# A change to a kernel

A Trainium2 kernel in raw Bass. Each change is traced through the code before it is run; then its result is given, and at the end why.

## The inputs

From the reference program:

~~~python
kernel_name = 'mk_macaron_d1_jaxref_r8_9bcf20'
~~~

The reference program's inputs, by name, type and shape:

~~~text
L0_attn_X: float32 [8, 256, 256]
L0_attn_W_in: float32 [256, 768]
L0_attn_b_in: float32 [768]
L0_attn_W_out: float32 [256, 256]
L0_attn_b_out: float32 [256]
L0_attn_gamma: float32 [256]
L0_attn_beta: float32 [256]
L0_ffn_router_weight: float32 [16, 256]
L0_ffn_router_bias: float32 [16]
L0_ffn_gate_up_proj: float32 [16, 256, 512]
L0_ffn_gate_up_proj_bias: float32 [16, 512]
L0_ffn_down_proj: float32 [16, 256, 256]
L0_ffn_down_proj_bias: float32 [16, 256]
~~~

## The kernel

This version passes the check below. Parts that the changes do not touch are left out, as marked.

~~~python
from contextlib import ExitStack
import numpy as np
import concourse.bass as bass
from concourse import mybir
ALU = mybir.AluOpType
ACT = mybir.ActivationFunctionType
F32 = mybir.dt.float32
F16 = mybir.dt.float16
BF16 = mybir.dt.bfloat16
I32 = mybir.dt.int32
U32 = mybir.dt.uint32
AX_X = mybir.AxisListType.X
P = 128
BATCH, SEQ, D = 8, 256, 256
TOKENS = BATCH * SEQ
NT = TOKENS // P
GT = 4
NG = NT // GT
C = D // P
EXPERTS, TOP_K = 16, 4
HID = 256
GU = 2 * HID
UNROLL = 4
YL = 4
LATE = 2
TILES = TOKENS * TOP_K // P + EXPERTS - 1
LONG = 2 * UNROLL
TILES = -(-TILES // LONG) * LONG
ROT = D // 2
HALF = ROT // 2
LIMIT, ALPHA = 7.0, 1.702
EPS = 1e-5
BW = GU + D
OUT_BANKS = (7, 5, 6, 7)
BROWS = 3 * (EXPERTS + 1)
BCOL = (EXPERTS + 1) * BW // P
WE = C * GU + C * D
WB = EXPERTS // NG
GRAMS = WB * WE // P
GRAMS_AT = 2
SUMS_AT = GRAMS_AT + GRAMS // 2
LO_AT = SUMS_AT + 12
BEFORE_STORES = (3, 5, 8, 10)
POOL_E = WB - 1
STEP_E = 2
H_SCALE = 256.0
XBUF = 3
CONST = {}
for _n, _w in (("ident", P), ("iota", EXPERTS), ("seg", EXPERTS * NT), ("tid1", NT), ("part128", 1), ("emask", EXPERTS + 1),
               ("spare1", TILES), ("cos", 2 * ROT), ("sin", 2 * ROT)):
    CONST[_n] = (sum(w for _, w in CONST.values()), _w)
CONST_W = sum(w for _, w in CONST.values())
PW = {"rw": (0, C * EXPERTS), "gamma": (C * EXPERTS, C), "beta": (C * EXPERTS + C, C), "bq": (C * EXPERTS + 2 * C, C)}
PW_W = C * EXPERTS + 3 * C
T_LIM, T_NLIM, T_S, T_ALPHA, T_HID, T_Y, T_W = range(7)
def macaron_kernel(nc, x, consts, consts16, rbias, pweights, w_in, w_out, w_exp, bias, out):
    x_v = x.rearrange("(i p) d -> p i d", p=P)
    out_v = out.rearrange("(i p) d -> p i d", p=P)
    xn_dram = nc.dram_tensor("xn_dram", [TOKENS, 2 * D], F16, kind="Internal").ap()
    y_dram = nc.dram_tensor("y_dram", [TOP_K * TOKENS + TILES * P, D], F32, kind="Internal").ap()
    y_v = y_dram[0:TOP_K * TOKENS, :].rearrange("(k i p) d -> p k i d", k=TOP_K, p=P)
    bias_dram = [nc.dram_tensor(f"bias_dram{w}", [3, (EXPERTS + 1) * w], BF16, kind="Internal").ap()
                 for w in (GU, D)]
    xn_v = xn_dram.rearrange("(i p) d -> p i d", p=P)
    with ExitStack() as ctx:
        def sb(name, shape, dt=F32):
            return ctx.enter_context(nc.sbuf_tensor(name, shape, dt))
        def sem(name):
            return ctx.enter_context(nc.semaphore(name))
        bank = [ctx.enter_context(nc.psum_tensor(f"bank{n}", [P, 512], F32)) for n in range(8)]
        wexp = sb("wexp", [P, EXPERTS, WE])
        w16 = wexp[:, :, :].bitcast(F16)
        biases = sb("biases", [P, BW], BF16)
        pick = sb("pick", [P, EXPERTS + 2], BF16)
        bkv, bout = biases[:, 0:2 * D], biases[:, 2 * D:BW]
        X = sb("X", [P, NT, D])
        xnT = sb("xnT", [P, 2, C, GT * P])
        win = sb("win", [P, C, 3 * D])
        wout = sb("wout", [P, C, D])
        cst = sb("cst", [P, CONST_W])
        rb = sb("rb", [P, EXPERTS])
        pw = sb("pw", [P, PW_W])
        xn = sb("xn", [P, XBUF, GT, D])
        xs = sb("xs", [P, 2, GT, 2 * D], F16)
        onesb = sb("onesb", [P, P], BF16)
        cst16 = sb("cst16", [P, 3 * P], F16)
        lowm, iota16, ident16 = cst16[:, 0:P], cst16[:, P:2 * P], cst16[:, 2 * P:3 * P]
        wdiag = sb("wdiag", [P, WB, P])
        wsq = sb("wsq", [P, EXPERTS])
        wtot = sb("wtot", [P, EXPERTS])
        wint = sb("wint", [P, 3, EXPERTS], I32)
        wscale = sb("wscale", [P, EXPERTS])
        winv = sb("winv", [P, EXPERTS])
        table = sb("table", [P, EXPERTS, T_W])
        cols = sb("cols", [P, 4, T_W])
        epsc = sb("epsc", [P, 1])
        stats = sb("stats", [P, 3, GT, 6])
        mv = sb("mv", [P, 3, GT, 2])
        rstd = sb("rstd", [P, 3, GT])
        tops = sb("tops", [P, NT, 8])
        wk = sb("wk", [P, NT, TOP_K])
        gidx = sb("gidx", [P, TILES], U32)
        sidx = sb("sidx", [P, TILES], U32)
        etile = sb("etile", [1, P], I32)
        gcol = sb("gcol", [P, UNROLL], U32)
        scol = sb("scol", [P, UNROLL], U32)
        WORK = 24 * 256
        work = sb("work", [P, WORK])
        def wk_area(at, *shape):
            n = int(np.prod(shape))
            names = "abc"[:len(shape)]
            v = work[:, at:at + n]
            if len(shape) == 1:
                return v
            return v.rearrange(f"p ({' '.join(names)}) -> p {' '.join(names)}",
                               **{names[i]: shape[i] for i in range(len(shape))})
        xg = wk_area(0, 4 * D).bitcast(F16).rearrange("p (u d) -> p u d", u=4)
        yb = wk_area(4 * D, 4, D)
        xT = wk_area(8 * D, 2 * D).bitcast(F16).rearrange("p (b h c n) -> p b h c n", b=2, h=2, c=C)
        hT = wk_area(10 * D, 2 * D).bitcast(F16).rearrange("p (b h c n) -> p b h c n", b=2, h=2, c=C)
        gate = wk_area(12 * D, 2, D)
        up = wk_area(14 * D, 2, D)
        prod = wk_area(16 * D, 2, D)
        sig = wk_area(18 * D, 2, D)
        hid = wk_area(20 * D, 2, D)
        yc = wk_area(0, 2, TOP_K, D)
        yl = wk_area(0, YL, TOP_K, D)
        logits = sb("logits", [P, NT, EXPERTS])
        topi = sb("topi", [P, NT, 8], U32)
        topif = wk_area(256, NT, TOP_K)
        hot = wk_area(512, TOP_K, EXPERTS, NT)
        hot2 = wk_area(1536, 2, EXPERTS * NT)
        mask = wk_area(2048, EXPERTS * NT // 2).bitcast(F16)
        pre = wk_area(2304, EXPERTS * NT // 2).bitcast(F16)
        posall = wk_area(2560, EXPERTS, NT)
        hotpos = wk_area(2816, TOP_K, EXPERTS, NT)
        pos = wk_area(3840, TOP_K * NT)
        jf = wk_area(3904, TOP_K * NT)
        sf = wk_area(3968, TOP_K * NT)
        posi = wk_area(4032, TOP_K * NT).bitcast(I32)
        ji = wk_area(4096, TOP_K * NT).bitcast(I32)
        cnti = wk_area(4160, EXPERTS).bitcast(I32)
        nt128 = wk_area(4176, EXPERTS).bitcast(I32)
        tend = wk_area(4192, EXPERTS)
        base = wk_area(4208, EXPERTS)
        ecmp = wk_area(4224, EXPERTS)
        ecol = wk_area(4240, 1)
        wsum = wk_area(448, NT)
        wrec = wk_area(464, NT)
        codes = wk_area(4244, TOP_K, TILES)
        csum = wk_area(4564, TILES)
        ksum = wk_area(4644, TILES)
        ppres = wk_area(4724, TILES)
        RING = 8
        slot_hot = wk_area(4804, RING * P // 2).bitcast(F16).rearrange("p (r s) -> p r s", r=RING)
        tile_hot = wk_area(4804 + RING * P // 2, RING * TILES // 2).bitcast(F16).rearrange("p (r s) -> p r s", r=RING)
        kv = wk_area(2048, GT, 2 * D)
        rot = wk_area(4096, 2, ROT)
        rots = wk_area(4352, 2, 2 * ROT)
        kvprod = wk_area(4864, GT, D)
        junk = wk_area(5888, D)
        att_buf = sb("att_buf", [P, 2 * C * D + C * GT * P])
        aw = att_buf[:, 0:2 * C * D].rearrange("p (b c d) -> p b c d", b=2, c=C)
        qT = att_buf[:, 2 * C * D:].rearrange("p (c n) -> p c n", c=C)
        raw_places = [wexp[:, e + STEP_E, :] for e in range(EXPERTS - STEP_E)]
        raw_places += [att_buf[:, 0:WE], win[:, :, :].rearrange("p c n -> p (c n)")]
        ones32 = wk_area(0, P)
        ssq = sb("ssq", [P, GT, 2])
        nrm = sb("nrm", [P, GT, 2])
        rkv = sb("rkv", [P, GT])
        amix = sb("amix", [P, 2, C])
        BIAS_AT = WORK - 9 * BCOL // 2
        bsrc = wk_area(BIAS_AT, BCOL)
        bres = wk_area(BIAS_AT + BCOL, BCOL)
        bres2 = wk_area(BIAS_AT + 2 * BCOL, BCOL)
        bpart = wk_area(BIAS_AT + 3 * BCOL, 3 * BCOL // 2).bitcast(BF16).rearrange("p (n j) -> p n j", n=3)
        def const(name):
            at, w = CONST[name]
            return cst[:, at:at + w]
        def experts_into_registers(numbers, engine):
            _, values = nc.values_load_multi_w_load_instructions(
                numbers, engines=[engine], min_val=0, max_val=EXPERTS - 1,
                skip_runtime_bounds_check_because="the routing bounds them by EXPERTS - 1")
            return values
        def sums_bank(g):
            return bank[7] if g < NG - 1 else bank[0]
        def turned(b):
            return bank[b][:, 0:D].bitcast(F16)
        def pwt(name):
            at, w = PW[name]
            return pw[:, at:at + w]
        rw = pwt("rw").rearrange("p (c e) -> p c e", c=C)
        const_in, pw_in, attw_in = map(
            sem, ("const_in", "pw_in", "attw_in"))
        w_loaded = [sem(f"w_loaded{b}") for b in range(NG)]
        table_set, bias_split, bias_stored, bias_rows, ones_set = map(
            sem, ("table_set", "bias_split", "bias_stored", "bias_rows", "ones_set"))
        w_grams, w_diag, w_sums, w_scales, w_hi, w_scaled, w_lo, w_lo_dve = map(
            sem, ("w_grams", "w_diag", "w_sums", "w_scales", "w_hi", "w_scaled", "w_lo", "w_lo_dve"))
        x_in = [sem(f"x_in{g}") for g in range(NG)]
        dve_step = sem("dve_step")
        out_stored = sem("out_stored")
        def signals(tag, names, **lists):
            one = {n: sem(f"{tag}_{n}") for n in names.split()}
            one.update({n: [sem(f"{tag}_{n}{m}") for m in range(count)] for n, count in lists.items()})
            return one
        FFN = ("var std xn xn_ps xnT logit_ps logit wexp_in wexp pre cnt_ps hot slot_hot tile_hot place_ps cols gcol scol ecol etile_ps "
               "etile gidx sidx xhi xlo xt_ps xt tcols gu_ps gate up prod sig hid ht_ps hid_hi hid_lo y_ps y")
        ffn = [signals(f"ffn{f}", FFN + (" combined", " combined tile_hot_pool")[f], xn_stored=2, gathered=UNROLL, scattered=UNROLL,
                       y_back=(2, YL)[f])
               for f in range(2)]
        att = signals("att", "var std xin xn xn_ps xnT kv_ps kv ssq norm rots xsum kvpass kvprod rkv a_ps amix aw q_ps qT o_ps x2")
        block = ctx.enter_context(nc.Block())
        @block.sync
        def _(sp):
            sp.dma_start(cst[:, :], consts).then_inc(const_in, 16)
            sp.dma_start(cst16[:, :], consts16).then_inc(const_in, 16)
            for g in range(NG):
                sp.dma_start(X[:, g * GT:(g + 1) * GT, :], x_v[:, g * GT:(g + 1) * GT, :]).then_inc(x_in[g], 16)
            sp.dma_start(pw[:, :], pweights).then_inc(pw_in, 16)
            sp.dma_start(rb[:, :], rbias.partition_broadcast(P)).then_inc(pw_in, 16)
            sp.dma_start(bsrc, bias).then_inc(pw_in, 16)
            for e in range(EXPERTS):
                sp.dma_start(raw_places[e], w_exp[:, e, :]).then_inc(w_loaded[e // WB], 16)
                if e in BEFORE_STORES:
                    g = BEFORE_STORES.index(e)
                    sp.wait_ge(ffn[0]["xn_stored"][g % 2], 16 * (g // 2 + 1))
            sp.wait_ge(w_hi, EXPERTS)
            sp.wait_ge(w_lo_dve, NG)
            sp.dma_start(win[:, :, :], w_in).then_inc(attw_in, 16)
            sp.dma_start(wout[:, :, :], w_out).then_inc(attw_in, 16)
            for f in range(2):
                ring, buf = ((2, yc), (YL, yl))[f]
                for u in range(UNROLL):
                    sp.wait_ge(ffn[f]["scattered"][u], 16 * TILES // UNROLL)
                for i in range(NT):
                    if i >= ring:
                        sp.wait_ge(ffn[f]["combined"], i - ring + 1)
                    sp.dma_start(buf[:, i % ring], y_v[:, :, i, :]).then_inc(ffn[f]["y_back"][i % ring], 16)
            for i in range(NT):
                sp.wait_ge(ffn[1]["combined"], i + 1)
                sp.dma_start(out_v[:, i, :], X[:, i, :]).then_inc(out_stored, 16)
            sp.wait_ge(out_stored, 16 * NT)
        @block.gpsimd
        def _(pool):
            nc.gpsimd.memset(onesb[:, :], 1.0).then_inc(ones_set, 1)
            nc.gpsimd.memset(epsc[:, :], EPS).then_inc(ones_set, 1)
            nc.gpsimd.memset(ones32, 1.0).then_inc(ones_set, 1)
            nc.gpsimd.memset(biases[:, :], 0.0).then_inc(ones_set, 1)
            def split_lo(s, g, xb):
                pool.wait_ge(s["xhi"], g + 1)
                nc.gpsimd.tensor_tensor(xs[:, g % 2, :, D:2 * D], xn[:, xb], xs[:, g % 2, :, 0:D],
                                        ALU.subtract).then_inc(s["xlo"], 1)
            def weights_lo(g):
                for e in range(g * WB, g * WB + POOL_E):
                    pool.wait_ge(w_scaled, g * POOL_E + e % WB + 1)
                    nc.gpsimd.tensor_tensor(w16[:, e, WE:2 * WE], raw_places[e], w16[:, e, 0:WE],
                                            ALU.subtract).then_inc(w_lo, 1)
            def tile_hots(s):
                pool.wait_ge(const_in, 32)
                pool.wait_ge(s["hot"], 1)
                for n in range(2, TOP_K * NT, 3):
                    if n >= RING:
                        pool.wait_ge(s["place_ps"], n - RING + 1)
                    nc.gpsimd.tensor_scalar(tile_hot[:, n % RING, :], iota16[:, 0:TILES], jf[:, n:n + 1],
                                            const("tid1")[:, n % NT:n % NT + 1], ALU.is_equal,
                                            ALU.mult).then_inc(s["tile_hot_pool"], 1)
            def tile(s, j, u, lo):
                if lo + UNROLL < TILES:
                    pool.wait_ge(s["xt_ps"], j + 1)
                    gather(s, j + UNROLL, u)
                if lo >= LATE:
                    scatter(s, j - LATE, (u - LATE) % UNROLL, lo - LATE)
            def copy_cols(s, dst, src, signal, count):
                nc.gpsimd.tensor_copy(dst, src).then_inc(signal, 1)
                pool.wait_ge(signal, count)
                pool.sem_inc(s["cols"], 1)
            def gather(s, j, u):
                copy_cols(s, gcol[:, u:u + 1], gidx[:, bass.ds(j, 1)], s["gcol"], j + 1)
                nc.gpsimd.indirect_dma_start(
                    out=xg[:, u, :], out_offset=None, in_=xn_dram,
                    in_offset=bass.IndirectOffsetOnAxis(ap=gcol[:, u:u + 1], axis=0)).then_inc(s["gathered"][u], 16)
            def scatter(s, j, u, lo):
                if lo >= UNROLL:
                    pool.wait_ge(s["scattered"][u], 4 * j - 4 * u)
                pool.wait_ge(s["y"], j + 1)
                copy_cols(s, scol[:, u:u + 1], sidx[:, bass.ds(j, 1)], s["scol"], j + 1)
                nc.gpsimd.indirect_dma_start(
                    out=y_dram, out_offset=bass.IndirectOffsetOnAxis(ap=scol[:, u:u + 1], axis=0),
                    in_=yb[:, u, :], in_offset=None).then_inc(s["scattered"][u], 16)
            def bias_parts_to_rows():
                pool.wait_ge(bias_split, 1)
                sides = ((0, GU), (GU, D))
                for dram, (at, w) in zip(bias_dram, sides):
                    nc.gpsimd.dma_start(dram.rearrange("n (p j) -> p n j", p=P),
                                        bpart[:, :, BCOL * at // BW:BCOL * (at + w) // BW]).then_inc(bias_stored, 16)
                pool.wait_ge(bias_stored, 32)
                pool.wait_ge(ones_set, 4)
                for dram, (at, w) in zip(bias_dram, sides):
                    nc.gpsimd.dma_start(biases[0:BROWS, at:at + w],
                                        dram.rearrange("n (e w) -> (n e) w", w=w)).then_inc(bias_rows, 16)
            def attention(s, front):
                for g in range(NG + 1):
                    for t in range(GT):
# ... lines 305 to 313 left out
                        nc.gpsimd.tensor_tensor(rots[:, n % 2, :].rearrange("p (m d) -> p m d", m=2),
                                                k_and_v[:, :, 0:ROT], sin, ALU.mult).then_inc(s["rots"], 1)
                        if t == 0 and g >= 2:
                            pool.wait_ge(s["a_ps"], g - 1)
                        nc.gpsimd.tensor_tensor(kvprod[:, t, ROT:D], k_and_v[:, 0, ROT:D], k_and_v[:, 1, ROT:D],
# ... lines 319 to 328 left out
            for f in range(2):
                s = ffn[f]
                if f == 1:
                    attention(att, s)
                    tile_hots(s)
                else:
                    split_lo(s, 0, 0)
                    bias_parts_to_rows()
                    for g in range(1, NG):
                        split_lo(s, g, g % XBUF)
                    for g in range(NG):
                        weights_lo(g)
                pool.wait_ge(s["gidx"], 1)
                pool.wait_ge(s["sidx"], 1)
# ... lines 343 to 356 left out
        def _(act):
            act.wait_ge(ones_set, 3)
            def std_of(s, count, b):
                act.wait_ge(s["var"], count)
                nc.scalar.activation(rstd[:, b, :], mv[:, b, :, 1], ACT.Sqrt, bias=epsc[:, 0:1]).then_inc(s["std"], 1)
            def split_hi(s, g, xb):
                act.wait_ge(s["xn"], g + 1)
                if g >= 2:
                    act.wait_ge(s["xn_stored"][g % 2], 16 * (g // 2))
                nc.scalar.activation(xs[:, g % 2, :, 0:D], xn[:, xb], ACT.Copy).then_inc(s["xhi"], 1)
            def store_xn(s, g):
                act.wait_ge(s["xlo"], g + 1)
                nc.scalar.dma_start(xn_v[:, g * GT:(g + 1) * GT, :], xs[:, g % 2]).then_inc(s["xn_stored"][g % 2], 16)
            def weights_hi(g):
                act.wait_ge(w_scales, g + 1)
                for e in range(g * WB, (g + 1) * WB):
                    b, n = divmod(e - STEP_E, WB)
                    if e >= STEP_E and n < POOL_E:
                        act.wait_ge(w_lo, b * POOL_E + n + 1)
                    elif e >= STEP_E:
# ... lines 377 to 383 left out
            def take_xnT(s, g, b, tb):
                for c in range(C):
                    act.wait_ge(s["xn_ps"], C * g + c + 1)
                    nc.scalar.activation(xnT[:, tb, c, :], bank[b + c][:, :], ACT.Copy).then_inc(s["xnT"], 1)
# ... lines 388 to 401 left out
            def weights_exp(s):
                act.wait_ge(s["wexp_in"], 1)
                nc.scalar.activation(wk[:, :, :], wk[:, :, :], ACT.Exp).then_inc(s["wexp"], 1)
# ... lines 405 to 417 left out
            def take_xt(s, j, u, lo, e):
                act.wait_ge(s["xt_ps"], j + 1)
                if lo >= 2:
                    act.wait_ge(s["gu_ps"], j - 1)
                nc.scalar.activation(xT[:, u % 2].rearrange("p h c n -> p (h c n)"), turned(u % 2),
                                     ACT.Copy).then_inc(s["xt"], 1)
                if lo >= 4:
                    act.wait_ge(s["hid"], j - 3)
                    act.wait_ge(s["y"], j - 3)
                nc.scalar.activation(cols[:, u, :], table[:, bass.ds(e, 1), :].rearrange("p o n -> p (o n)"),
                                     ACT.Copy).then_inc(s["tcols"], 1)
            def hidden_hi(s, j, b, lo):
                act.wait_ge(s["ht_ps"], j + 1)
                if lo >= 2:
                    act.wait_ge(s["y_ps"], j - 1)
                nc.scalar.activation(hT[:, b, 0].rearrange("p c n -> p (c n)"), bank[4 + b][:, 0:D],
                                     ACT.Copy).then_inc(s["hid_hi"], 1)
            def take_y(s, j, u, lo):
                act.wait_ge(s["y_ps"], j + 1)
                act.wait_ge(s["tcols"], j + 1)
                if lo >= 4:
                    act.wait_ge(s["scattered"][u], 4 * j - 4 * u)
                nc.scalar.activation(yb[:, u], bank[6 + u % 2][:, 0:D], ACT.Copy,
                                     scale=cols[:, u, T_Y:T_Y + 1]).then_inc(s["y"], 1)
            def tile_loop(s):
                act.wait_ge(s["etile"], 1)
                act.wait_ge(table_set, 1)
                def experts_of(j, count):
                    return experts_into_registers(etile[0:1, bass.ds(j, count)], mybir.EngineType.Activation)
                e = experts_of(0, LONG + 1)
                take_xt(s, 0, 0, 0, e[0])
# ... lines 449 to 455 left out
                for u in range(LONG):
                    j = TILES - LONG + u
                    tile(s, j, u, u < LONG - 1, True, True, j, e[u + 1] if u < LONG - 1 else None)
                hidden_hi(s, TILES - 1, 1, TILES - 1)
                take_y(s, TILES - 2, 2, TILES - 2)
                take_y(s, TILES - 1, 3, TILES - 1)
            def take_kv(s, g, t):
# ... lines 463 to 467 left out
                nc.scalar.activation(kv[:, t, :], bank[2 + n % 2][:, :], ACT.Copy).then_inc(s["kv"], 1)
                if t == 0 and g >= 1:
                    act.wait_ge(s["norm"], g)
                for m in range(2):
# ... lines 472 to 475 left out
            def attention(s, front):
                for g in range(NG + 1):
                    if g < NG:
                        std_of(s, 2 * g + 1, 0)
                        std_of(s, 2 * g + 2, 1)
                        if g >= 1:
                            act.wait_ge(s["q_ps"], C * g)
                        if g >= 1:
                            std_of(front, g, 2)
                        for c in range(C):
                            act.wait_ge(s["xn_ps"], C * g + c + 1)
                            nc.scalar.activation(xnT[:, 0, c, :], bank[c][:, :], ACT.Identity,
                                                 bias=pwt("beta")[:, c:c + 1],
                                                 scale=pwt("gamma")[:, c:c + 1]).then_inc(s["xnT"], 1)
                        for t in range(GT):
                            take_kv(s, g, t)
                    else:
                        std_of(front, g, 2)
                    if g >= 2:
                        store_xn(front, g - 2)
                    if g >= 1:
                        split_hi(front, g - 1, 2)
                        if g >= 2:
                            act.wait_ge(front["logit_ps"], g - 1)
                        take_xnT(front, g - 1, 0, 1)
                    if g < NG:
                        act.wait_ge(s["ssq"], 2 * GT * (g + 1))
                        if g >= 1:
                            act.wait_ge(s["rkv"], g)
                        nc.scalar.activation(nrm[:, :, :], ssq[:, :, :], ACT.Sqrt).then_inc(s["norm"], 1)
                        for c in range(C):
                            act.wait_ge(s["q_ps"], C * g + c + 1)
                            if g >= 1:
                                act.wait_ge(s["o_ps"], GT * g)
                            nc.scalar.activation(qT[:, c, :], bank[5 + c][:, :], ACT.Identity,
                                                 bias=pwt("bq")[:, c:c + 1]).then_inc(s["qT"], 1)
                store_xn(front, NG - 1)
            act.wait_ge(pw_in, 48)
            ffn_front(ffn[0])
            tile_loop(ffn[0])
            attention(att, ffn[1])
            weights_exp(ffn[1])
            tile_loop(ffn[1])
        @block.tensor
        def _(pe):
            ident = const("ident")
            def group_transposes(s, g, b, xb):
                for c in range(C):
                    for t in range(GT):
                        mm = nc.tensor.transpose(bank[b + c][:, t * P:(t + 1) * P],
                                                 xn[:, xb, t, c * P:(c + 1) * P], ident)
                    mm.then_inc(s["xn_ps"], 1)
            def router(s, g, b, tb):
                pe.wait_ge(s["xnT"], C * (g + 1))
                for t in range(GT):
                    for c in range(C):
                        mm = nc.tensor.matmul(bank[b][:, t * EXPERTS:(t + 1) * EXPERTS],
                                              xnT[:, tb, c, t * P:(t + 1) * P], rw[:, c, :],
                                              start=(c == 0), stop=(c == C - 1))
                mm.then_inc(s["logit_ps"], 1)
            def ffn_front(s):
                for g in range(NG):
                    pe.wait_ge(s["xn"], g + 1)
                    if g >= 2:
                        pe.wait_ge(s["xnT"], C * (g - 1))
                    group_transposes(s, g, C * (g % 2), g % XBUF)
                    if g >= 2:
                        pe.wait_ge(s["logit"], g - 1)
                    if g == NG - 1:
                        sum_partitions(0)
                    router(s, g, 4 + g % 2, g % 2)
                    for k in range(GRAMS * g // (NG - 1), GRAMS * (g + 1) // (NG - 1) if g < NG - 1 else 0):
                        gram(0, k)
            def gram(g, k):
                e, b = divmod(k, WE // P)
                if k == 0:
                    pe.wait_ge(w_loaded[g], 16 * WB)
                    if g >= 1:
                        pe.wait_ge(w_scales, g)
                block = raw_places[g * WB + e].bitcast(BF16).rearrange("p (b n two) -> p b n two", n=P,
                                                                      two=2)[:, b, :, 1]
                mm = nc.tensor.matmul(sums_bank(g)[:, e * P:(e + 1) * P], block, block,
                                      start=(b == 0), stop=(b == WE // P - 1))
                if k == GRAMS - 1:
                    mm.then_inc(w_grams, 1)
            def sum_partitions(g):
                pe.wait_ge(w_diag, g + 1)
                pe.wait_ge(ones_set, 3)
                nc.tensor.matmul(sums_bank(g)[:, 0:WB], ones32, wsq[:, g * WB:(g + 1) * WB],
                                 start=True, stop=True).then_inc(w_sums, 1)
            def weights_norms(g):
                for k in range(GRAMS):
                    gram(g, k)
                sum_partitions(g)
            def routing(s, first):
                if first:
                    weights_norms(1)
                pe.wait_ge(s["pre"], 1)
                nc.tensor.matmul(bank[6][:, 0:EXPERTS * NT], onesb[:, :], pre, start=True, stop=False)
                nc.tensor.matmul(bank[6][:, 0:EXPERTS * NT], lowm, mask, start=False, stop=True)
                nc.tensor.matmul(bank[6][:, EXPERTS * NT:EXPERTS * NT + EXPERTS], onesb[:, :],
                                 pre.rearrange("p (e i) -> p e i", e=EXPERTS)[:, :, NT - 1],
                                 start=True, stop=True).then_inc(s["cnt_ps"], 1)
                if first:
                    weights_norms(2)
                pe.wait_ge(s["ecol"], 1)
                nc.tensor.matmul(bank[6][0:1, 0:P], ecol, ident, start=True, stop=True).then_inc(s["etile_ps"], 1)
                for n in range(TOP_K * NT):
                    if first and GRAMS_AT <= n < SUMS_AT:
                        gram(3, 2 * (n - GRAMS_AT))
                        gram(3, 2 * (n - GRAMS_AT) + 1)
                    if first and n == SUMS_AT:
                        sum_partitions(3)
                    pe.wait_ge(s["slot_hot"], n + 1)
                    if first:
                        pe.wait_ge(s["tile_hot"], n + 1)
                    elif n % 3 == 2:
                        pe.wait_ge(s["tile_hot_pool"], n // 3 + 1)
                    else:
                        pe.wait_ge(s["tile_hot"], n - n // 3 + 1)
                    k, i = divmod(n, NT)
                    nc.tensor.matmul(bank[7][:, k * TILES:(k + 1) * TILES], slot_hot[:, n % RING, :],
                                     tile_hot[:, n % RING, :], start=(i == 0),
                                     stop=(i == NT - 1)).then_inc(s["place_ps"], 1)
            def turn_x(s, j, u, lo):
                pe.wait_ge(s["gathered"][u], 4 * j - 4 * u + 16)
                if lo >= 2:
                    pe.wait_ge(s["xt"], j - 1)
                for c in range(2 * C):
                    mm = nc.tensor.transpose(turned(u % 2)[:, c * P:(c + 1) * P], xg[:, u, c * P:(c + 1) * P], ident16)
                mm.then_inc(s["xt_ps"], 1)
            def expert(w, e, at, n):
                return w16[:, bass.ds(e, 1), w * WE + at:w * WE + at + n].rearrange("p o n -> p (o n)")
            PARTS = ((0, 0), (0, 1), (1, 0))
            def bias_product(acc, e, at, w):
                nc.tensor.matmul(acc, pick[:, bass.ds(e, 1)].to_broadcast([P, P]), biases[:, at:at + w],
                                 start=True, stop=False)
            def gate_up(s, j, b, lo, e):
                if lo >= 2:
                    pe.wait_ge(s["up"], j - 1)
                acc = bank[2 + b][:, :]
                bias_product(acc, e, 0, GU)
                pe.wait_ge(s["xt"], j + 1)
                for c in range(C):
                    for x, w in PARTS:
                        mm = nc.tensor.matmul(acc, xT[:, b, x, c, :], expert(w, e, c * GU, GU),
                                              start=False, stop=(c == C - 1 and (x, w) == PARTS[-1]))
                mm.then_inc(s["gu_ps"], 1)
            def turn_h(s, j, b, lo):
                pe.wait_ge(s["hid"], j + 1)
                if lo >= 2:
                    pe.wait_ge(s["hid_lo"], j - 1)
                for c in range(C):
                    mm = nc.tensor.transpose(bank[4 + b][:, c * P:(c + 1) * P], hid[:, b, c * P:(c + 1) * P], ident)
                mm.then_inc(s["ht_ps"], 1)
            def down(s, j, b, lo, e):
                if lo >= 2:
                    pe.wait_ge(s["y"], j - 1)
                acc = bank[6 + b][:, 0:D]
                bias_product(acc, e, GU, D)
                pe.wait_ge(s["hid_lo"], j + 1)
                for c in range(C):
                    for h, w in PARTS:
                        mm = nc.tensor.matmul(acc, hT[:, b, h, c, :], expert(w, e, C * GU + c * D, D),
                                              start=False, stop=(c == C - 1 and (h, w) == PARTS[-1]))
                mm.then_inc(s["y_ps"], 1)
            def tile(s, j, u, nxt, prv, prv2, lo, e, e2):
                if nxt:
                    turn_x(s, j + 1, (u + 1) % UNROLL, lo + 1)
                gate_up(s, j, u % 2, lo, e)
                if prv:
                    turn_h(s, j - 1, (u + 1) % 2, lo - 1)
                if prv2:
                    down(s, j - 2, u % 2, lo - 2, e2)
            def experts_of(j, count):
                return experts_into_registers(etile[0:1, bass.ds(j, count)], mybir.EngineType.PE)
            def tile_loop(s, first):
                pe.wait_ge(s["etile"], 1)
                if first:
                    pe.wait_ge(w_lo, NG * POOL_E)
                    pe.wait_ge(w_lo_dve, NG)
# ... lines 657 to 660 left out
                for u in range(LONG):
                    tile(s, u, u, True, u >= 1, u >= 2, u, e[u], e[u - 2] if u >= 2 else None)
                with pe.Fori(LONG, TILES - 2 * LONG + 1, LONG) as j0:
                    e = experts_of(j0 - 2, LONG + 2)
# ... lines 665 to 673 left out
            def mix(s, g):
                pe.wait_ge(s["rkv"], g + 1)
                pe.wait_ge(s["kvprod"], GT * (g + 1))
                pe.wait_ge(s["kvpass"], GT * (g + 1))
                for b in range(2):
                    for c in range(C):
                        for h in range(2):
                            t = 2 * b + h
                            mm = nc.tensor.matmul(bank[4][:, 2 * b + c:2 * b + c + 1],
                                                  kvprod[:, t, c * P:(c + 1) * P], rkv[:, t:t + 1],
                                                  start=(h == 0), stop=(h == 1))
                mm.then_inc(s["a_ps"], 1)
            def project(s, g):
                for t in range(GT):
# ... lines 688 to 690 left out
                    if t == 0:
                        pe.wait_ge(s["qT"], C * (g + 1))
                    if t == 0 and g >= 1:
                        pe.wait_ge(s["x2"], n)
                    elif t == GT - 1:
# ... lines 696 to 702 left out
            def keys_values(s, g):
                pe.wait_ge(s["xnT"], C * (g + 1))
                for t in range(GT):
                    n = g * GT + t
                    if n >= 2:
                        pe.wait_ge(s["kv"], n - 1)
                        pe.wait_ge(s["ssq"], 2 * (n - 1))
                    nc.tensor.matmul(bank[2 + n % 2][:, :], pick[:, EXPERTS:EXPERTS + 1].to_broadcast([P, P]), bkv, start=True, stop=False)
                    for c in range(C):
                        mm = nc.tensor.matmul(bank[2 + n % 2][:, :], xnT[:, 0, c, t * P:(t + 1) * P],
                                              win[:, c, D:3 * D], start=False, stop=(c == C - 1))
                    mm.then_inc(s["kv_ps"], 1)
            def queries(s, g):
                if g >= 1:
                    pe.wait_ge(s["x2"], GT * g)
                for m in range(C):
                    if g >= 1:
                        pe.wait_ge(s["qT"], C * (g - 1) + m + 1)
                    for c in range(C):
                        mm = nc.tensor.matmul(bank[5 + m][:, :], win[:, c, m * P:(m + 1) * P], xnT[:, 0, c, :],
                                              start=(c == 0), stop=(c == C - 1))
                    mm.then_inc(s["q_ps"], 1)
# ... lines 725 to 760 left out
        def _(dve):
            done = [0]
            V = nc.vector
            def step(ins):
                done[0] += 1
                ins.then_inc(dve_step, 1)
                return done[0]
            def settled(n=None):
                dve.wait_ge(dve_step, done[0] if n is None else n)
            def aggregate(s, b):
                settled()
                for t in range(GT):
                    m = V.bn_aggr(mv[:, b, t, :], stats[:, b, t, :])
                    if t < GT - 1:
                        step(m)
                    else:
                        m.then_inc(s["var"], 1)
            def normalise(s, b, count, src, dst, signal):
                dve.wait_ge(s["std"], count)
                step(V.reciprocal(rstd[:, b, :], rstd[:, b, :]))
                dve.wait_ge(s["var"], count)
                settled()
                for t in range(GT):
                    m = V.tensor_scalar(dst(t), src(t), mv[:, b, t, 0:1], rstd[:, b, t:t + 1],
                                        ALU.subtract, ALU.mult)
                    if t == GT - 1:
                        m.then_inc(signal, 1)
                    else:
                        step(m)
            def top4(s, g, b):
                dve.wait_ge(s["logit_ps"], g + 1)
                V.tensor_tensor(logits[:, g * GT:(g + 1) * GT, :],
                                bank[b][:, 0:GT * EXPERTS].rearrange("p (t e) -> p t e", e=EXPERTS),
                                rb[:, :].unsqueeze(1).to_broadcast([P, GT, EXPERTS]),
                                ALU.add).then_inc(s["logit"], 1)
                dve.wait_ge(s["logit"], g + 1)
                for t in range(g * GT, (g + 1) * GT):
                    step(V.max(tops[:, t, :], logits[:, t, :]))
                settled()
                for t in range(g * GT, (g + 1) * GT):
                    step(V.max_index(topi[:, t, :], tops[:, t, :], logits[:, t, :]))
            def ffn_front(s):
                def stats_of(g):
                    dve.wait_ge(x_in[g], 16)
                    for t in range(GT):
                        step(V.bn_stats(stats[:, g % 2, t, :], X[:, g * GT + t, :]))
                    aggregate(s, g % 2)
                stats_of(0)
                for g in range(NG):
# ... lines 810 to 816 left out
                    if g >= 1:
                        top4(s, g - 1, 4 + (g - 1) % 2)
                scales(0)
                top4(s, NG - 1, 4 + (NG - 1) % 2)
            def scales(g):
                a, b = g * WB, (g + 1) * WB
                dve.wait_ge(w_grams, g + 1)
                if g >= 1:
                    settled()
                step(V.tensor_tensor(wdiag[:, :, :], sums_bank(g)[:, :].rearrange("p (e n) -> p e n", e=WB),
                                     const("ident").unsqueeze(1).to_broadcast([P, WB, P]), ALU.mult))
                settled()
                V.tensor_reduce(wsq[:, a:b], wdiag[:, :, :], AX_X, ALU.add).then_inc(w_diag, 1)
                dve.wait_ge(w_sums, g + 1)
                step(V.tensor_copy(wtot[:, a:b], sums_bank(g)[:, 0:WB]))
                settled()
                step(V.tensor_scalar(wint[:, 0, a:b], wtot[:, a:b].bitcast(I32), 23, None, ALU.logical_shift_right))
                settled()
                step(V.tensor_scalar(wint[:, 1, a:b], wint[:, 0, a:b], 1.0, None, ALU.add))
                settled()
                step(V.tensor_scalar(wint[:, 2, a:b], wint[:, 1, a:b], 1, None, ALU.logical_shift_right))
                settled()
                step(V.tensor_scalar(wint[:, 0, a:b], wint[:, 2, a:b], 38.0, -1.0, ALU.max, ALU.mult))
                step(V.tensor_scalar(wint[:, 1, a:b], wint[:, 2, a:b], 38.0, 49.0, ALU.max, ALU.add))
                settled()
                step(V.tensor_scalar(wint[:, 2, a:b], wint[:, 0, a:b], 205.0, None, ALU.add))
                step(V.tensor_scalar(winv[:, a:b].bitcast(I32), wint[:, 1, a:b], 23, None, ALU.logical_shift_left))
                settled()
                V.tensor_scalar(wscale[:, a:b].bitcast(I32), wint[:, 2, a:b], 23, None,
                                ALU.logical_shift_left).then_inc(w_scales, 1)
            def weights_lo(g):
                e = (g + 1) * WB - 1
                dve.wait_ge(w_hi, e + 1)
                V.scalar_tensor_tensor(w16[:, e, WE:2 * WE], raw_places[e], wscale[:, e:e + 1], w16[:, e, 0:WE],
                                       ALU.mult, ALU.subtract).then_inc(w_lo_dve, 1)
            def make_table():
                dve.wait_ge(w_scales, NG)
                settled()
                for k, src, factor in ((T_LIM, wscale, LIMIT), (T_NLIM, wscale, -LIMIT), (T_S, wscale, 1.0),
                                       (T_ALPHA, winv, ALPHA), (T_Y, winv, 1 / H_SCALE)):
                    step(V.tensor_scalar(table[:, :, k], src[:, :], factor, None, ALU.mult))
                step(V.scalar_tensor_tensor(table[:, :, T_HID], winv[:, :], H_SCALE, winv[:, :], ALU.mult,
                                            ALU.mult))
                for at, factor in ((EXPERTS, 1.0), (EXPERTS + 1, 1 / H_SCALE)):
                    step(V.tensor_scalar(pick[:, at:at + 1], const("emask")[:, EXPERTS:EXPERTS + 1], factor, None,
                                         ALU.mult))
                V.tensor_tensor(pick[:, 0:EXPERTS], const("emask")[:, 0:EXPERTS], wscale[:, :],
                                ALU.mult).then_inc(table_set, 1)
            def split_biases():
                outputs = bsrc[:, BCOL * GU // BW:BCOL]
                step(V.tensor_scalar(outputs, outputs, H_SCALE, None, ALU.mult))
                settled()
                step(V.tensor_copy(bpart[:, 0, :], bsrc))
                settled()
                step(V.tensor_tensor(bres, bsrc, bpart[:, 0, :], ALU.subtract))
                settled()
                step(V.tensor_copy(bpart[:, 1, :], bres))
                settled()
                step(V.tensor_tensor(bres2, bres, bpart[:, 1, :], ALU.subtract))
                settled()
                V.tensor_copy(bpart[:, 2, :], bres2).then_inc(bias_split, 1)
            def routing(s, first):
                settled()
                step(V.tensor_copy(topif[:, :, :], topi[:, :, 0:TOP_K]))
                V.tensor_tensor(wk[:, :, :], tops[:, :, 0:TOP_K],
                                tops[:, :, 0:1].to_broadcast([P, NT, TOP_K]), ALU.subtract).then_inc(s["wexp_in"], 1)
                settled()
                step(V.tensor_tensor(hot[:, :, :, :],
                                     const("iota").unsqueeze(1).unsqueeze(3)
                                     .to_broadcast([P, TOP_K, EXPERTS, NT]),
                                     topif.rearrange("p i k -> p k i").unsqueeze(2)
                                     .to_broadcast([P, TOP_K, EXPERTS, NT]), ALU.is_equal))
                settled()
                flat = hot.rearrange("p k e i -> p k (e i)")
                step(V.tensor_tensor(hot2, flat[:, 0:2, :], flat[:, 2:4, :], ALU.add))
                settled()
                step(V.tensor_tensor(mask, hot2[:, 0, :], hot2[:, 1, :], ALU.add))
                settled()
                V.tensor_tensor_scan(pre, const("seg"), mask, 0.0, ALU.mult, ALU.add).then_inc(s["pre"], 1)
                if first:
                    scales(1)
                    weights_lo(0)
                dve.wait_ge(s["cnt_ps"], 1)
                step(V.tensor_scalar(cnti, bank[6][:, EXPERTS * NT:EXPERTS * NT + EXPERTS], float(P - 1), None, ALU.add))
                settled()
                step(V.tensor_scalar(nt128, cnti, 7, 7, ALU.logical_shift_right, ALU.logical_shift_left))
                settled()
                step(V.tensor_tensor_scan(tend, onesb[:, 0:EXPERTS], nt128, 0.0, ALU.mult, ALU.add))
                settled()
                step(V.tensor_tensor(base, tend, nt128, ALU.subtract))
                settled()
                step(V.tensor_tensor(posall[:, :, :],
                                     bank[6][:, 0:EXPERTS * NT].rearrange("p (e i) -> p e i", e=EXPERTS),
                                     base.unsqueeze(2).to_broadcast([P, EXPERTS, NT]), ALU.add))
                settled()
                step(V.tensor_tensor(hotpos.rearrange("p k e i -> p k (e i)"), flat,
                                     posall.rearrange("p e i -> p (e i)").unsqueeze(1)
                                     .to_broadcast([P, TOP_K, EXPERTS * NT]), ALU.mult))
                step(V.tensor_scalar(ecmp, tend, const("part128"), None, ALU.is_le))
                settled()
                step(V.tensor_reduce(pos.rearrange("p (k i) -> p k i", k=TOP_K),
                                     hotpos.rearrange("p k e i -> p k i e"), AX_X, ALU.add))
                step(V.tensor_reduce(ecol, ecmp, AX_X, ALU.add))
                settled()
                step(V.tensor_copy(posi, pos))
                V.tensor_scalar(ecol, ecol, float(EXPERTS - 1), None, ALU.min).then_inc(s["ecol"], 1)
                settled()
                step(V.tensor_scalar(ji, posi, 7, None, ALU.logical_shift_right))
                settled()
                V.tensor_copy(jf, ji).then_inc(s["hot"], 1)
                dve.wait_ge(s["hot"], 1)
                step(V.scalar_tensor_tensor(sf, jf, -float(P), pos, ALU.mult, ALU.add))
                settled()
                if first:
                    scales(2)
                    weights_lo(1)
                for n in range(TOP_K * NT):
                    if first and n == SUMS_AT:
                        scales(3)
                        make_table()
                    if first and n == LO_AT:
                        weights_lo(2)
                    if n >= RING:
                        dve.wait_ge(s["place_ps"], n - RING + 1)
                    if first or n % 3 != 2:
                        V.tensor_scalar(tile_hot[:, n % RING, :], iota16[:, 0:TILES], jf[:, n:n + 1],
                                        const("tid1")[:, n % NT:n % NT + 1], ALU.is_equal,
                                        ALU.mult).then_inc(s["tile_hot"], 1)
                    V.tensor_scalar(slot_hot[:, n % RING, :], iota16, sf[:, n:n + 1], None,
                                    ALU.is_equal).then_inc(s["slot_hot"], 1)
                dve.wait_ge(s["wexp"], 1)
                step(V.tensor_reduce(wsum, wk[:, :, :], AX_X, ALU.add))
                settled()
                step(V.reciprocal(wrec, wsum))
                settled()
                step(V.scalar_tensor_tensor(wk[:, :, :], wk[:, :, :], 0.5,
                                            wrec.unsqueeze(2).to_broadcast([P, NT, TOP_K]), ALU.mult, ALU.mult))
                dve.wait_ge(s["etile_ps"], 1)
                V.tensor_copy(etile[0:1, :], bank[6][0:1, 0:P]).then_inc(s["etile"], 1)
                dve.wait_ge(s["place_ps"], TOP_K * NT)
                step(V.tensor_copy(codes[:, :, :], bank[7][:, 0:TOP_K * TILES].rearrange("p (k j) -> p k j", k=TOP_K)))
                settled()
                step(V.tensor_reduce(csum, codes.rearrange("p k j -> p j k"), AX_X, ALU.add))
                settled()
                V.tensor_scalar(gidx[:, :], csum, -1.0, 0.0, ALU.add, ALU.max).then_inc(s["gidx"], 1)
                step(V.tensor_scalar(ksum, codes[:, 1, :], 0.0, float(TOKENS), ALU.is_gt, ALU.mult))
                step(V.scalar_tensor_tensor(ppres, csum, 0.0, const("spare1"), ALU.is_equal, ALU.mult))
                for k in (2, 3):
                    step(V.tensor_scalar(codes[:, k, :], codes[:, k, :], 0.0, float(k * TOKENS), ALU.is_gt, ALU.mult))
                settled()
                step(V.tensor_tensor(ksum, ksum, codes[:, 2, :], ALU.add))
                step(V.tensor_tensor(ppres, ppres, csum, ALU.add))
                settled()
                step(V.tensor_tensor(ksum, ksum, codes[:, 3, :], ALU.add))
                settled()
                V.scalar_tensor_tensor(sidx[:, :], ksum, -1.0, ppres, ALU.add, ALU.add).then_inc(s["sidx"], 1)
            def tile(s, j, u, lo):
                b = u % 2
                gu = bank[2 + b]
                def col(k):
                    return cols[:, u % UNROLL, k:k + 1]
                dve.wait_ge(s["tcols"], j + 1)
                dve.wait_ge(s["gu_ps"], j + 1)
                if lo >= 2:
                    dve.wait_ge(s["sig"], j - 1)
                V.tensor_scalar(gate[:, b], gu[:, 0:HID], col(T_LIM), None, ALU.min).then_inc(s["gate"], 1)
                V.tensor_scalar(up[:, b], gu[:, HID:GU], col(T_LIM), col(T_NLIM), ALU.min, ALU.max).then_inc(s["up"], 1)
                if lo >= 1:
                    hidden_lo(s, j - 1, (u + 1) % 2)
                dve.wait_ge(s["gate"], j + 1)
                dve.wait_ge(s["up"], j + 1)
                V.scalar_tensor_tensor(prod[:, b], up[:, b], col(T_S), gate[:, b], ALU.add,
                                       ALU.mult).then_inc(s["prod"], 1)
                dve.wait_ge(s["prod"], j + 1)
                dve.wait_ge(s["sig"], j + 1)
                if lo >= 2:
                    dve.wait_ge(s["ht_ps"], j - 1)
                V.scalar_tensor_tensor(hid[:, b], prod[:, b], col(T_HID), sig[:, b], ALU.mult,
                                       ALU.mult).then_inc(s["hid"], 1)
            def hidden_lo(s, j, b):
                dve.wait_ge(s["hid_hi"], j + 1)
                V.tensor_tensor(hT[:, b, 1].rearrange("p c n -> p (c n)"), bank[4 + b][:, 0:D],
                                hT[:, b, 0].rearrange("p c n -> p (c n)"), ALU.subtract).then_inc(s["hid_lo"], 1)
            def tile_loop(s):
                for u in range(LONG):
                    tile(s, u, u, u)
                with dve.Fori(LONG, TILES - LONG + 1, LONG) as j0:
                    for u in range(LONG):
                        tile(s, j0 + u, u, LONG)
                hidden_lo(s, TILES - 1, 1)
            def combine(s, i, k, after, ring, buf):
                if k == 0:
                    dve.wait_ge(s["y_back"][i % ring], 16 * (i // ring + 1))
                else:
                    settled(after)
                m = V.scalar_tensor_tensor(X[:, i, :], buf[:, i % ring, k, :], wk[:, i, k:k + 1], X[:, i, :],
                                           ALU.mult, ALU.add)
                if k < TOP_K - 1:
                    return step(m)
                m.then_inc(s["combined"], 1)
            def combine_and_rotate(s, before, g, t):
                i, n = g * GT + t, (g - 1) * GT + t
                after = combine(before, i, 0, None, 2, yc) if g < NG else None
                if g >= 1:
                    dve.wait_ge(s["kv"], n + 1)
# ... lines 1022 to 1038 left out
                if g >= 1:
                    settled(at_rot)
                    if t == 0 and g >= 2:
                        dve.wait_ge(s["a_ps"], g - 1)
                    V.tensor_tensor(kvprod[:, t, 0:ROT], rot[:, 0, :], rot[:, 1, :],
# ... lines 1044 to 1048 left out
            def attention(s, before, front):
                for g in range(NG + 1):
# ... lines 1051 to 1071 left out
                    if g >= 1:
# ... lines 1073 to 1078 left out
                        for b in range(2):
                            for c in range(C):
                                m = V.tensor_scalar(aw[:, b, c, :], wout[:, c, :], amix[:, b, c:c + 1], None, ALU.mult)
                                if c < C - 1:
                                    step(m)
                                else:
                                    m.then_inc(s["aw"], 1)
                    if g < NG:
# ... lines 1087 to 1109 left out
            routing(ffn[0], True)
            weights_lo(NG - 1)
            tile_loop(ffn[0])
            dve.wait_ge(attw_in, 32)
# ... lines 1114 to 1121 left out
def _constants():
    p = np.arange(P)
    c = np.zeros((P, CONST_W), np.float32)
    def put(name, v):
        at, w = CONST[name]
        c[:, at:at + w] = np.asarray(v, np.float32).reshape(-1, w) if np.ndim(v) else v
    put("ident", np.eye(P))
    put("iota", np.tile(np.arange(EXPERTS), (P, 1)))
    put("seg", np.tile((np.arange(EXPERTS * NT) % NT != 0), (P, 1)))
# ... lines 1131 to 1139 left out
    c16 = np.concatenate([(p[:, None] < p[None, :]) - 1.0, np.tile(p, (P, 1)), np.eye(P)], 1).astype(np.float16)
    return c, c16
def kernel(**inputs):
    import concourse.bacc as _bacc
# ... lines 1144 to 1147 left out
    def chunks(w):
        return w.reshape(C, P, -1).transpose(1, 0, 2)
    w_in = chunks(a["attn_W_in"][:, perm3])
    w_out = chunks(a["attn_W_out"][perm, :])
# ... lines 1152 to 1165 left out
    for name, v in sent.items():
        v = np.ascontiguousarray(v)
        arrays[f"in_{name}"] = v
        args.append(nc.dram_tensor(f"in_{name}", v.shape, mybir.dt.from_np(v.dtype), kind="ExternalInput").ap())
    args.append(nc.dram_tensor("out", [TOKENS, D], F32, kind="ExternalOutput").ap())
    macaron_kernel(nc, *args)
    r = _run(nc, [arrays], core_ids=[0])
    return r.results[0]["out"].reshape(BATCH, SEQ, D)
~~~

## The check

Each version is built for the chip and then run in the instruction-level simulator with its race detector on. The run must end, and the outputs must be finite and agree with the reference within bounds. A version can fail by a data race, a semaphore race, a deadlock, NaN or inf, wrong values, a read of memory that it has not written, or a refusal by the build. The simulator fills memory that was never written with NaN and refuses most reads of bytes that still belong to an earlier tile.

## Change 1, to the kernel above

~~~diff
--- before.py
+++ after.py
@@ -39,8 +39,9 @@
 GRAMS = WB * WE // P
 GRAMS_AT = 2
 SUMS_AT = GRAMS_AT + GRAMS // 2
+EARLY_AT = 6
 LO_AT = SUMS_AT + 12
-BEFORE_STORES = (3, 5, 8, 10)
+BEFORE_STORES = (4, 7, 10, 13)
 POOL_E = WB - 1
 STEP_E = 2
 H_SCALE = 256.0
@@ -183,7 +184,7 @@
                 skip_runtime_bounds_check_because="the routing bounds them by EXPERTS - 1")
             return values
         def sums_bank(g):
-            return bank[7] if g < NG - 1 else bank[0]
+            return bank[7] if g < 2 else bank[g - 2]
         def turned(b):
             return bank[b][:, 0:D].bitcast(F16)
         def pwt(name):
@@ -550,7 +551,7 @@
                 e, b = divmod(k, WE // P)
                 if k == 0:
                     pe.wait_ge(w_loaded[g], 16 * WB)
-                    if g >= 1:
+                    if g == 1:
                         pe.wait_ge(w_scales, g)
                 block = raw_places[g * WB + e].bitcast(BF16).rearrange("p (b n two) -> p b n two", n=P,
                                                                       two=2)[:, b, :, 1]
@@ -927,10 +928,10 @@
                 dve.wait_ge(s["hot"], 1)
                 step(V.scalar_tensor_tensor(sf, jf, -float(P), pos, ALU.mult, ALU.add))
                 settled()
-                if first:
-                    scales(2)
-                    weights_lo(1)
                 for n in range(TOP_K * NT):
+                    if first and n == EARLY_AT:
+                        scales(2)
+                        weights_lo(1)
                     if first and n == SUMS_AT:
                         scales(3)
                         make_table()
~~~

### Trace

1. The diff, in order.
 - `EARLY_AT = 6` is a new constant, a loop index.
 - `BEFORE_STORES` goes from (3, 5, 8, 10) to (4, 7, 10, 13). It moves the SP waits on `xn_stored` among the 16 weight loads.
 - `sums_bank`: g = 0, 1 keep bank 7. g = 2 moves from bank 7 to bank 0, and g = 3 from bank 0 to bank 1.
 - `gram`: the wait on `w_scales` stays for g == 1 only. It goes for g = 2 and g = 3.
 - DVE `routing`: `scales(2)` and `weights_lo(1)` move from before the placement loop to n == 6 inside it.

2. Constants: WE = 2·512 + 2·256 = 1536, WB = 4, GRAMS = 4·1536/128 = 48. SUMS_AT = 2 + 24 = 26, LO_AT = 38, TILES = 80, RING = 8. So `gram(3, ...)` runs two at a time at PE n = 2..25, and `sum_partitions(3)` runs at n = 26.

3. SP order. Load e = 0..4, wait `xn_stored[0]` >= 16; load 5..7, wait `xn_stored[1]` >= 16; load 8..10, wait [0] >= 32; load 11..13, wait [1] >= 32; load 14, 15. Can a later wait starve a load that a store needs? Against the old order, every load has the same waits before it or fewer: e = 7 used to follow stores 0 and 1, now store 0; e = 11 used to follow four stores, now three. e = 14 and 15 follow all four in both. `w_loaded[0]` needs e = 0..3, which precede any wait. No new dependency arises. The thresholds also stay sound, because `split_hi` waits `xn_stored[g % 2]` >= 16·(g // 2) before the second store of a slot, so the two DMAs are not in flight together.

4. Does an earlier load overwrite live bytes? Loads go to `wexp[:, e + STEP_E, :]`, then `att_buf`, then `win`. Load e = 13 writes slot 15; ACT's high half for e = 15 writes that slot only after `w_scales` >= 4. `att_buf` and `win` are attention's buffers, and SP overwrites `win` only after `w_hi` and `w_lo_dve`. No printed line uses them earlier.

5. Bank 0 at g = 2. Who used it before? In `ffn_front` the PE transposes write banks 0, 1 at g = 0, 2 and banks 2, 3 at g = 1, 3; `take_xnT` on ACT reads them and increments `xnT`. The router at g = 3 does `pe.wait_ge(s["xnT"], C * (g + 1))`, that is 8, which counts all ACT reads. `weights_norms(2)` comes later on the PE queue, in `routing`. So `gram(2, 0)` writes bank 0 after the last ACT read; bank 1 is covered by the same wait.

6. Removed wait for g = 2: `w_scales` >= 2. It protected bank 7 from being rewritten while DVE read sums of g = 1. Now g = 2 writes bank 0, which `scales(1)` does not touch. Bank 7's next PE write is the place matmul at n = 0, guarded by `pe.wait_ge(s["slot_hot"], n + 1)`. On DVE, `scales(1)` with its `tensor_copy` from bank 7 and the `settled()` after it stands before `dve.wait_ge(s["cnt_ps"], 1)`, hence before the first `slot_hot`. The read is complete before the increment.

7. Removed wait for g = 3: `w_scales` >= 3. DVE may still be reading bank 0 for `wtot` of g = 2 while `gram(3, 0)` starts at PE n = 2. Do they share a bank? No: gram 3 is in bank 1, place matmuls in bank 7, the DVE read in bank 0. The Trainium skill's PSUM page counts collisions per bank and quadrant, so these are separate.

8. Inside bank 0: PE `sum_partitions(2)` overwrites columns 0..3 after `w_diag` >= 3. DVE increments `w_diag` with the reduce, which follows a `settled()` on the multiply that read bank 0. So read precedes write. `wtot` is copied after `w_sums` >= 3. For bank 1 the same lines hold with 4.

9. Accumulation bits. In gram, each e is one chain of 12 matmuls at its own 128 columns, first with `start`; later chains clear bits of finished chains only, data stays. Gram 3 (bank 1) interleaves with place chains (bank 7), so neither clears the other. All 512 columns are written before DVE reads them.

10. Deadlock around n == 6. PE after `cnt_ps`: 48 grams of g = 2, then waits `w_diag` >= 3. DVE: passes `cnt_ps`, issues `ecol`, `hot`, then n = 0..5, all with n < RING so no `place_ps` wait. At n = 6 it waits `w_grams` >= 3, which PE reaches with no DVE help, then sets `w_diag` 3. PE sums, sets `w_sums` 3; DVE finishes, `w_scales` 3. PE waits `ecol` (already set) and goes on to n = 0..5. The cycle does not exist.

11. `weights_lo(1)` at n = 6: e = 7, waits `w_hi` >= 8. ACT needs `w_scales` 2 (set), `w_lo_dve` 1 from `weights_lo(0)` (issued before `cnt_ps`), and Pool's `w_lo`, whose loop for f = 0 waits only `w_scaled`. Part of `weights_hi` and the ACT front are left out; no printed wait there needs a place result. PE meanwhile may block on `w_loaded[3]` at n = 2, which depends on the stores, and no store line waits on a DVE n >= 6 product. At n = 6 PE waits `slot_hot` 7 until DVE returns.

12. Middle and last trips. DVE n = 8 waits `place_ps` >= 1, already possible. n = 26: DVE waits `w_grams` >= 4; PE issues grams 46, 47 at n = 25 before its `slot_hot` wait, and slot 25 exists. PE at n = 26 waits `w_diag` 4, which DVE then sets. n = 38: `weights_lo(2)`, after `w_scales` 3 long since. n = 63 is untouched.

13. Shared scratch: `wdiag` and `wint` are reused by `scales(2)` after `settled()`, with `w_sums` already met for g = 1; the order of the three calls on DVE is unchanged, with six ring iterations between `scales(1)` and `scales(2)`. `ones32` sits at work 0..127; `topif` starts at 256 and the rings lie at 4804..5635. `xg`, which covers it, is gathered only after `gidx`, which is after `scales(3)`.

14. Raw weights: gram 3 reads raw 12..15 (slots 14, 15, `att_buf`, `win`). ACT's group 2 writes slots 8..12 and waits `w_scales` >= 3, after gram 2 read slots 10..13. Slots 14, 15 are written only after `w_scales` 4. No overlap arises from the earlier gram 3.

15. Banks 0 and 1 later: `turn_x` writes them after `gathered`, hence after `gidx`, after DVE's reads in `scales(2)` and `scales(3)`. Ordered.

16. Weighing: no fault found. The riskiest access is gram 3 running beside DVE's read of the g = 2 sums without the `w_scales` wait; `bank[g - 2]` closes it by separating banks 0 and 1, and `slot_hot` closes bank 7. The forecast is a pass, with the left-out ACT lines as the remaining doubt.

Verdict before the run: it passes the check (chance of passing: 92 in 100).

### Result

The version passed the check.

## Why change 1 passed

A near version failed with a data race:

~~~text
PsumBankConflict: PSUM bank conflict (core 0): DVE READ(bank7) and the earlier PE WRITE(bank7) both use PSUM bank 7, partitions 0-31, and nothing orders them: the earlier instruction is PE instruction #226 and engine DVE is only synchronized with PE instructions through #214.
Prior Instruction I-2824 :  PE Matmult wait:S[ffn0_tile_hot]>=5 out=[dt.float32@bank7_set:[[512, 128], [1, 80]]] in=[dt.float16@work_set+10952:[[12288, 128], [1, 80]], dt.float16@work_set+10120:[[12288, 128], [1, 128]]] start_tensor_calc=False stop_tensor_calc=False tile_size=(128, 128) tile_position=(0, 0)  update:S[ffn0_place_ps]++1
[cut]
~~~

From that version to this one:

~~~diff
--- before.py
+++ after.py
@@ -185,5 +185,5 @@
             return values
         def sums_bank(g):
-            return bank[7] if g < NG - 1 else bank[0]
+            return bank[7] if g < 2 else bank[g - 2]
         def turned(b):
             return bank[b][:, 0:D].bitcast(F16)
@@ -552,5 +552,5 @@
                 if k == 0:
                     pe.wait_ge(w_loaded[g], 16 * WB)
-                    if 1 <= g < NG - 1:
+                    if g == 1:
                         pe.wait_ge(w_scales, g)
                 block = raw_places[g * WB + e].bitcast(BF16).rearrange("p (b n two) -> p b n two", n=P,
~~~

The weakest place is the `wtot` copy in `scales(2)`, now run at n == 6. DVE has by then released `slot_hot` 0 to 5, so PE may run place matmuls 0 to 5, which write bank 7, while DVE reads the sums. Nothing waits for those matmuls; `w_sums` covers only the sum before them. What keeps it right is `bank[7] if g < 2 else bank[g - 2]`: the g = 2 sums are in bank 0, gram 3 is in bank 1, and place matmuls are in bank 7.

The near version had `bank[7] if g < NG - 1 else bank[0]`, so g = 2 stayed in bank 7. Its message names the place matmul with `tile_hot` >= 5, that is n = 4, and a DVE read of bank 7. The DVE instruction's name is cut; it is likely the `wtot` copy. Counting matmuls back from #226 through places 3 to 0, six grams and the `etile` matmul gives #214 as `sum_partitions(2)`, the last one DVE had waited for.

In the kernel before the change `scales(2)` stood before the loop, so the first `slot_hot` came after the read. The deciding rule, one bank and quadrant for one engine at a time, is in the Trainium skill's PSUM page and in the message. This kernel on a chip: not run.

The trace in hindsight. The forecast was right. Step 7 decided it: it put the DVE read in bank 0, gram 3 in bank 1 and the place matmuls in bank 7, which is what the near version lacked. Step 6 correctly kept `slot_hot` as the guard for the g = 1 sums. Step 11 rested partly on left-out `weights_hi` and ACT lines; the pass settles that no deadlock arises there in the simulator.

To carry over. When a PSUM read moves into a loop whose earlier trips already release another engine's matmuls, check which bank those matmuls write. A semaphore met before them does not order the read against them.
